# A change to a kernel

A Trainium2 kernel in raw Bass. Each change is traced through the code before it is run; then its result is given, and at the end why.

## The inputs

From the reference program:

~~~python
kernel_name = 'mk_gnn_ffn_d1_gnn_r8_54cc2d'
~~~

The reference program's inputs, by name, type and shape:

~~~text
x: float32 [12500, 256]
src: int32 [212500]
dst: int32 [212500]
edge_weight: float32 [212500]
L0_gnn_W: float32 [256, 256]
L0_gnn_b: float32 [256]
L0_ffn_gate_w: float32 [256, 8]
L0_ffn_gate_b: float32 [8]
L0_ffn_W1: float32 [8, 256, 512]
L0_ffn_b1: float32 [8, 512]
L0_ffn_W2: float32 [8, 512, 256]
L0_ffn_b2: float32 [8, 256]
~~~

## The kernel

This version passes the check below. Parts that the changes do not touch are left out, as marked.

~~~python
from contextlib import ExitStack
from dataclasses import dataclass, field
import concourse.bass as bass
from concourse import mybir
F32 = mybir.dt.float32
I32 = mybir.dt.int32
ALU = mybir.AluOpType
ACT = mybir.ActivationFunctionType
AX = mybir.AxisListType
P = 128
N, D = 12500, 256
E_EDGES = 212500
NX, H = 8, 512
KD = D // P
KH = H // P
EPS = 1e-5
CG = 8
GROUP = CG * P
NG = -(-E_EDGES // GROUP)
assert NG % 2 == 0
NCH = NG * CG
W = 80
WG = 64
MAX_WINDOWS = NG + N // WG + 1
R = 3
NT = -(-N // P)
LAST = N - (NT - 1) * P
NPAD = NT * P
RING = 16
# ... lines 30 to 51 stand in the diff
LBLOCKS = [(b, min(LB, LJ - b)) for b in range(0, LJ, LB)]
# ... lines 53 to 62 stand in the diff
        g += 1
    return g
@dataclass
class Turn:
    gather: int = -1
    sums: int = -1
    add: int = -1
# ... lines 70 to 73 left out
    choose: int = -1
    place: int = -1
    refill: int = -1
# ... lines 77 to 89 stand in the diff
        if with_sums:
            t.gather = tau if tau < NG else -1
            t.sums = tau - 1 if 0 <= tau - 1 < NG else -1
            t.add = tau - 2 if 0 <= tau - 2 < NG else -1
        busy = with_sums and tau < NG
        if lin < NT:
            ready = (tau - 2 >= group_of_tile(lin) + (1 if busy else 0)) if with_sums else lin in refill_at
# ... lines 97 to 110 left out
        for k in range(NK):
            end = PARTS[k][1] - 1
# ... lines 113 to 121 left out
        for _ in range(2 if busy else 4):
# ... lines 123 to 128 left out
        waiting = open_to - item_next
        n_steps = (1 + (waiting > 6 and tau % 2 == 0)) if busy else 3
        for _ in range(n_steps):
            entering = -1
            if item_next < open_to:
                entering = item_next
                item_next += 1
            step = (*seq, entering)
            if any(i >= 0 for i in step):
                t.steps.append(step)
            seq = [*seq[1:], entering]
        if turns and 0 <= turns[-1].linear < NT - XB:
# ... lines 141 to 149 stand in the diff
    return sum(t.linear >= 0 for t in PLAN[:g + 2])
for _g in range(NG):
    assert PER_GROUP * _g + BAND + W <= (RING + freed_before(_g)) * P
for _turn in PLAN:
    if _turn.linear >= 0:
        assert group_of_tile(_turn.linear) <= PLAN.index(_turn) - 2
# ... lines 156 to 161 stand in the diff
    with ExitStack() as s:
        sb = lambda name, shape, dt=F32: s.enter_context(nc.sbuf_tensor(name, shape, dt))
        ring = lambda name, n, shape, dt=F32: [sb(f"{name}{i}", shape, dt) for i in range(n)]
        sem = lambda name: s.enter_context(nc.semaphore(name))
        sems = lambda name, n: [sem(f"{name}{i}") for i in range(n)]
        B_SUM, B_TURN, B_XI, B_H, B_HT, B_Y, B_NODE, B_GATE = [
            s.enter_context(nc.psum_tensor(f"bank{i}", [P, 512], F32)) for i in range(8)]
        acc = sb("acc", [P, KD, RCOLS + W])
        w1, w2 = sb("w1", [P, NX, KD, H]), sb("w2", [P, NX, KH, D])
        b1T, b2B = sb("b1T", [P, NX * KH]), sb("b2B", [P, NX, D])
        gnn_wT, gnn_bB = sb("gnn_wT", [P, KD, D]), sb("gnn_bB", [P, D])
# ... lines 173 to 183 stand in the diff
        in_win, sums_n = sb("in_win", [P, CG]), sb("sums_n", [W, D])
        pre_rows = [a[:, 2 * i:2 * i + 2].rearrange("p e k n -> p (e k n)").rearrange("p (j f) -> p j f", f=D) for a in (w1, w2) for i in range(NX // 2)]
        pre_bn, pre_mv = ring("pre_bn", 2, [P, LB, 6]), ring("pre_mv", 2, [P, LB, 2])
        pre_std, pre_rstd, pre_shift = (sb(n, [P, LBUF, LB]) for n in ("pre_std", "pre_rstd", "pre_shift"))
        eps = sb("eps", [P, 1])
        x_t = ring("x_t", XB, [P, D])
        bn6, mv2 = sb("bn6", [P, 6]), sb("mv2", [P, 2])
        rstd, shift = ring("rstd", XB, [P, 1]), ring("shift", XB, [P, 1])
        var_n, half_n, guess_n, square_n, root_n = (sb(n, [P, 1]) for n in ("var_n", "half_n", "guess_n", "square_n", "root_n"))
        xs = sb("xs", [P, XR, XW])
        xs_i = xs[:].bitcast(I32)
        xnT = sb("xnT", [P, KD, P])
        prob, prob2, mask1, mask2, cand, both, pos = (sb(n, [P, NTM, NX]) for n in ("prob", "prob2", "mask1", "mask2", "cand", "both", "pos"))
        count_et, upto_et = sb("count_et", [P, NX * NTM]), sb("upto_et", [P, NX * NTM])
        keep_et = {n: sb(f"keep_et{n}", [P, NX * n]) for n in sorted(set(SIZES))}
# ... lines 199 to 215 stand in the diff
        set_zero, set_iota, set_rest, dve_set, flag_set, pre_step = sem("set_zero"), sem("set_iota"), sem("set_rest"), sem("dve_set"), sem("flag_set"), sem("pre_step")
        pre_in, pre_out = sems("pre_in", LBUF), sems("pre_out", LBUF)
        pre_stats, pre_aggr, pre_root, pre_inv, pre_coef, pre_norm = (
            sem("pre_stats"), sem("pre_aggr"), sem("pre_root"), sem("pre_inv"), sem("pre_coef"), sem("pre_norm"))
        rows_in, spread_ready = sems("rows_in", R), sem("spread_ready")
        summed, sums_n_ready, sums_turned, added, zeroed, folded = (
            sem("summed"), sem("sums_n_ready"), sem("sums_turned"), sem("added"), sem("zeroed"), sem("folded"))
        x_in, x_biased, lin_summed, x1_ready, x1_out = sems("x_in", XB), sem("x_biased"), sem("lin_summed"), sem("x1_ready"), sems("x1_out", XB)
        ln_stats, ln_aggr, ln_root, coef_ready, xn_ready = sem("ln_stats"), sem("ln_aggr"), sem("ln_root"), sem("coef_ready"), sem("xn_ready")
        xn_turned, xnT_ready, logits_done = sem("xn_turned"), sem("xnT_ready"), sem("logits_done")
# ... lines 226 to 234 stand in the diff
        block = s.enter_context(nc.Block())
        in_idx = [xs_i[:, q, 0:CG] for q in range(2)]
        def tile(t):
            return acc[:, :, t % RING * P:(t % RING + 1) * P]
        def valid_rows(t):
            return LAST if t == NT - 1 else P
# ... lines 241 to 248 left out
        def wait_sent(eng, k):
            eng.wait_ge(sent[k], 32 * SIZES[k])
        def part_of_item(i):
            return min(k for k in range(NK) if i < sure_items(k))
        def slot_runs(k):
            t0, t1 = PARTS[k]
            cut = min(t1, (t0 // XR + 1) * XR)
            return [(t0, cut - t0)] + ([(cut, t1 - cut)] if cut < t1 else [])
        @block.gpsimd
        def _(pool):
# ... lines 259 to 265 stand in the diff
                    pool.indirect_dma_start(rows[q][:, c, :], None, xhat,
                                            bass.IndirectOffsetOnAxis(ap=src_t[:, g * CG + c:g * CG + c + 1], axis=0)).then_inc(rows_in[q], 16)
            pool.wait_ge(set_zero, 1)
            pool.affine_select(out=ident[:], in_=ident[:], compare_op=ALU.not_equal, fill=1.0, base=0,
                               pattern=[[-1, P]], channel_multiplier=1)
# ... lines 271 to 278 stand in the diff
                           allow_small_or_imprecise_dtypes=True).then_inc(set_rest, 1)
            pool.wait_ge(src_in, 16)
            for q in range(LBUF):
# ... lines 282 to 284 left out
            def send(t):
                k, n = PART_OF[t], valid_rows(t)
                pool.wait_ge(routed, k + 1)
# ... lines 288 to 303 stand in the diff
                        if t.gather >= R:
                            pool.wait_ge(summed, t.gather - R + 1)
                        gather(t.gather, t.gather % R)
# ... lines 307 to 314 stand in the diff
                        pool.wait_ge(idx_ready, v * 2 + q - 1)
                        pool.sem_inc(rows_begun, 1)
                        for c in range(CG):
                            pool.indirect_dma_start(
                                rows[q][:, c, :], None, xhat,
                                bass.IndirectOffsetOnAxis(ap=in_idx[q][:, c:c + 1], axis=0)).then_inc(rows_in[q], 16)
            either(pool, turns, general)
        @block.sync
        def _(sp):
            def load_rows(b):
# ... lines 325 to 328 left out
                if b == NLB - 1:
                    sp.dma_start(pre_rows[q][0:LREST, n, :], x[P * LJ:N]).then_inc(pre_in[q], 16)
            def store_rows(b):
# ... lines 332 to 334 left out
                if b == NLB - 1:
                    sp.dma_start(xhat[P * LJ:N], pre_rows[q][0:LREST, n, :]).then_inc(pre_out[q], 16)
            for b in range(4):
                load_rows(b)
# ... lines 339 to 345 stand in the diff
                load_rows(b)
            for to, a in ((gnn_wT[:], gnn_wT_in), (gnn_bB[:], gnn_b.partition_broadcast(P))):
                sp.dma_start(to, a).then_inc(node_params, 16)
            for to, a in ((gate_wS[:], gate_w), (gate_bB[:], gate_b.partition_broadcast(P))):
                sp.dma_start(to, a).then_inc(gate_params, 16)
            def load_x(t):
                n = valid_rows(t)
                if t >= XB:
                    sp.wait_ge(xn_ready, t - XB + 1)
                    sp.wait_ge(x1_out[t % XB], 16 * (t // XB))
                sp.dma_start(x_t[t % XB][0:n, :], x[t * P:t * P + n, :]).then_inc(x_in[t % XB], 16)
            for b in range(NLB):
                store_rows(b)
                if b + LBUF - 2 >= LBUF and b + LBUF - 2 < NLB:
                    load_rows(b + LBUF - 2)
# ... lines 361 to 375 stand in the diff
            def load_xi(i):
                k = part_of_item(i)
# ... lines 378 to 389 stand in the diff
                sp.dma_start(tile(t), sums_d[:, :, t * P:(t + 1) * P]).then_inc(refilled[t % 4], 16)
            def turns(plan, fast):
                for t in plan:
                    if t.refill >= 0:
# ... lines 394 to 409 stand in the diff
                cols, size = KD * (RCOLS + W), KD * (NPAD + WG)
                n = 0
                for c0 in range(0, size, cols):
# ... lines 413 to 417 left out
                with sp.Fori(0, NG // 2) as v:
                    for q in range(2):
# ... lines 420 to 422 left out
                        base = sp.value_load(base_i[:, bass.ds(g, 1)], min_val=0, max_val=N - 1)
                        with sp.Fori(w0, w_end) as w:
                            at = nc.s_assert_within(base + (w - w0) * WG, 0, NPAD,
                                                    skip_runtime_bounds_check_because="the window holds a node below N")
                            here = sums_d[:, :, bass.ds(at, WG)]
                            sp.wait_ge(win_stored, w * 16 + 16)
                            sp.dma_start(win_sums, here).then_inc(win_loaded, 16)
                            sp.wait_ge(win_added, w + 1)
                            sp.dma_start(here, win_sums).then_inc(win_stored, 16)
# ... lines 432 to 435 left out
        def _(pe):
            pe.wait_ge(set_rest, 1)
            pe.wait_ge(dve_set, 1)
# ... lines 439 to 445 left out
            def sums(g):
                q = g % R
                pe.wait_ge(rows_in[q], 16 * CG * (g // R + 1))
# ... lines 449 to 494 left out
            def turn_xi(i):
                pe.wait_ge(xi_in[i % XI], 16 * (i // XI + 1))
                if i:
                    pe.wait_ge(xiT_ready, i)
                for b in range(KD):
                    done = nc.tensor.transpose(B_XI[:, b * P:(b + 1) * P], xi[i % XI][:, b * P:(b + 1) * P], ident[:])
                done.then_inc(xi_turned, 1)
            def up(i):
                if i == 0:
                    pe.wait_ge(w_in, 16 * 2 * NX)
                pe.wait_ge(listed, part_of_item(i) + 1)
                e = pe.value_load(item_e[:, i:i + 1], min_val=0, max_val=NX - 1)
                pe.wait_ge(xiT_ready, i + 1)
                if i:
                    pe.wait_ge(h_ready, i)
# ... lines 510 to 512 left out
                done.then_inc(h_summed, 1)
            def turn_h(i):
                pe.wait_ge(h_ready, i + 1)
                if i:
                    pe.wait_ge(hT_ready, i)
                for j in range(KH):
                    done = nc.tensor.transpose(B_HT[:, j * P:(j + 1) * P], h_sb[i % 2][:, j * P:(j + 1) * P], ident[:])
                done.then_inc(h_turned, 1)
            def down(i):
                e = pe.value_load(item_e[:, i:i + 1], min_val=0, max_val=NX - 1)
                pe.wait_ge(hT_ready, i + 1)
                if i:
                    pe.wait_ge(y_ready, i)
# ... lines 526 to 528 left out
                done.then_inc(y_summed, 1)
# ... lines 530 to 539 left out
            def turns(plan, fast):
# ... lines 541 to 560 left out
            def general():
                with pe.Fori(0, NG // 2) as v:
                    for q in range(2):
                        w0 = pe.value_load(win_start[:, bass.ds(v * 2 + q, 1)], min_val=0, max_val=MAX_WINDOWS)
                        w_end = pe.value_load(win_start[:, bass.ds(v * 2 + q + 1, 1)], min_val=1, max_val=MAX_WINDOWS)
                        with pe.Fori(w0, w_end) as w:
                            pe.wait_ge(rows_in[q], v * (16 * CG) + 16 * CG)
# ... lines 568 to 575 left out
        def _(act):
# ... lines 577 to 586 left out
            act.wait_ge(dve_set, 1)
# ... lines 588 to 600 left out
            act.dma_start(b2B[:].rearrange("p e f -> p (e f)"), b2.rearrange("e f -> (e f)").partition_broadcast(P)).then_inc(b2_in, 16)
            act.dma_start(b1T[:], b1_in).then_inc(b1_in_sem, 16)
            def copy_sums(g):
# ... lines 604 to 606 left out
                nc.scalar.activation(sums_n[:], B_SUM[0:W, 0:D], ACT.Copy).then_inc(sums_n_ready, 1)
            def normalise(t):
                if t >= XR:
                    wait_sent(act, PART_OF[t - XR])
                act.wait_ge(coef_ready, t + 1)
                nc.scalar.activation(xs[:, t % XR, 0:D], x_t[t % XB][:], ACT.Identity,
                                     bias=shift[t % XB][:], scale=rstd[t % XB][:]).then_inc(xn_ready, 1)
            def copy_xnT(t):
# ... lines 615 to 617 left out
                nc.scalar.activation(xnT[:].rearrange("p k n -> p (k n)"), B_GATE[:, D:2 * D], ACT.Copy).then_inc(xnT_ready, 1)
            def exponent(k):
                act.wait_ge(exp_ready, k + 1)
                nc.scalar.activation(prob[:, 0:SIZES[k], :], prob[:, 0:SIZES[k], :], ACT.Exp).then_inc(exp_done, 1)
            def copy_xiT(i):
                act.wait_ge(xi_turned, i + 1)
                if i >= 2:
                    act.wait_ge(h_summed, i - 1)
                nc.scalar.activation(xiT[i % 2][:].rearrange("p k n -> p (k n)"), B_XI[:, 0:D], ACT.Copy).then_inc(xiT_ready, 1)
            def copy_h(i):
                act.wait_ge(h_summed, i + 1)
                if i >= 2:
                    act.wait_ge(h_turned, i - 1)
                nc.scalar.activation(h_sb[i % 2][:], B_H[:], ACT.Copy).then_inc(h_ready, 1)
            def gelu(i):
                if i == 0:
                    act.wait_ge(b1_in_sem, 16)
                act.wait_ge(listed, part_of_item(i) + 1)
                e = act.value_load(item_e[:, i:i + 1], min_val=0, max_val=NX - 1)
                act.wait_ge(h_turned, i + 1)
                if i >= 2:
                    act.wait_ge(y_summed, i - 1)
# ... lines 640 to 642 left out
                done.then_inc(hT_ready, 1)
# ... lines 644 to 648 left out
            def turns(plan, fast):
# ... lines 650 to 667 left out
            def general():
                with act.Fori(1, NG // 2) as v:
                    for q in range(2):
                        act.wait_ge(win_group, v * 2 + q - 1)
                        nc.scalar.activation(in_idx[q], src_t[:, bass.ds((v * 2 + q) * CG, CG)], ACT.Copy).then_inc(idx_ready, 1)
            either(act, turns, general)
# ... lines 674 to 682 stand in the diff
                nc.vector.memset(keep_et[n][:], 1.0)
            nc.vector.memset(blank[:], 0.0).then_inc(dve_set, 1)
            pre = [0]
            def first_then(instruction):
                instruction.then_inc(pre_step, 1)
                pre[0] += 1
                dve.wait_ge(pre_step, pre[0])
            dve.wait_ge(base_in, 16)
            dve.wait_ge(last_in, 16)
            dve.wait_ge(set_iota, 1)
            first_then(nc.vector.tensor_copy(base_f[:], base_i[:]))
# ... lines 694 to 722 stand in the diff
                q, (_, n) = b % LBUF, LBLOCKS[b]
                some = [(P, j) for j in range(n)] + ([(LREST, n)] if b == NLB - 1 else [])
                dve.wait_ge(pre_in[q], 16 * (b // LBUF + 1 + (b == NLB - 1)))
# ... lines 726 to 734 left out
            def coefficients(b):
# ... lines 736 to 741 left out
                nc.vector.scalar_tensor_tensor(pre_shift[:, q, :], pre_mv[b % 2][:, :, 0], -1.0, pre_rstd[:, q, :],
                                               op0=ALU.mult, op1=ALU.mult).then_inc(pre_coef, 1)
# ... lines 744 to 755 left out
            def add_group(g, n_clear):
                at = dve.value_load(base_m[:, g:g + 1], min_val=0, max_val=RCOLS - 1)
                here = acc[:, :, bass.ds(at, W)]
# ... lines 759 to 763 left out
                nc.vector.tensor_tensor(here, here, B_TURN[:, 0:KD * W].rearrange("p (k w) -> p k w", k=KD),
                                        op=ALU.add).then_inc(added, 1)
            def fold(m, n_added):
                dve.wait_ge(added, n_added)
                nc.vector.tensor_tensor(acc[:, :, 0:W], acc[:, :, 0:W], acc[:, :, RCOLS:], op=ALU.add).then_inc(folded, 1)
                dve.wait_ge(folded, m)
                nc.vector.memset(acc[:, :, RCOLS:], 0.0)
            def add_x(t):
# ... lines 772 to 774 left out
                dve.wait_ge(x_in[b], 16 * (t // XB + 1))
                nc.vector.tensor_tensor(x_t[b][:], x_t[b][:], gnn_bB[:], op=ALU.add).then_inc(x_biased, 1)
            def node(t, fast):
# ... lines 778 to 780 left out
                nc.vector.tensor_tensor(x_t[b][:], x_t[b][:], B_NODE[:, 0:D], op=ALU.add).then_inc(x1_ready, 1)
# ... lines 782 to 784 left out
                nc.vector.bn_stats(bn6[:], x_t[b][:]).then_inc(ln_stats, 1)
# ... lines 786 to 796 left out
                nc.vector.scalar_tensor_tensor(shift[b][:], mv2[:, 0:1], -1.0, rstd[b][:], op0=ALU.mult, op1=ALU.mult).then_inc(coef_ready, 1)
            steps = [0]
            def then(instruction):
                instruction.then_inc(route_step, 1)
                steps[0] += 1
                dve.wait_ge(route_step, steps[0])
            def per_tile(a, n):
                return a[:, 0:n].unsqueeze(2).to_broadcast([P, n, NX])
            def per_expert(a, n):
                return a[:].unsqueeze(1).to_broadcast([P, n, NX])
            def softmax(k):
                n, t1 = SIZES[k], PARTS[k][1]
                pr = prob[:, 0:n, :]
                dve.wait_ge(logits_done, t1)
# ... lines 811 to 813 left out
                nc.vector.tensor_tensor(pr, pr, per_tile(top, n), op=ALU.subtract).then_inc(exp_ready, 1)
            def choose(k):
                n, t1 = SIZES[k], PARTS[k][1]
# ... lines 817 to 821 left out
                for mk, of in ((m1, pr), (m2, p2)):
# ... lines 823 to 827 left out
                    if of is pr:
                        then(nc.vector.scalar_tensor_tensor(p2, m1, -2.0, pr, op0=ALU.mult, op1=ALU.add))
                if t1 == NT:
                    for mk in (m1, m2):
                        then(nc.vector.tensor_scalar(mk[:, n - 1, :], mk[:, n - 1, :], valid[:], None, op0=ALU.mult))
                nc.vector.tensor_tensor(bo, m1, m2, op=ALU.add).then_inc(mask_ready, 1)
                dve.wait_ge(mask_ready, k + 1)
# ... lines 835 to 841 stand in the diff
                m1, m2, cd, bo, ps = (a[:, 0:n, :] for a in (mask1, mask2, cand, both, pos))
                counts, upto = count_et[:, 0:NX * n], upto_et[:, 0:NX * n]
                end_old, end = queue_end[k % 2], queue_end[1 - k % 2]
                by_expert = lambda a: a.rearrange("p (e t) -> p e t", e=NX)
                dve.wait_ge(ranked, k + 1)
                then(nc.vector.tensor_copy(by_expert(counts), B_GATE[:, n * NX:2 * n * NX].rearrange("p (t e) -> p e t", e=NX)))
                then(nc.vector.tensor_tensor_scan(upto, keep_et[n][:], counts, 0.0, op0=ALU.mult, op1=ALU.add))
                then(nc.vector.tensor_tensor(end[:], end_old[:], by_expert(upto)[:, :, n - 1], op=ALU.add))
                then(nc.vector.tensor_tensor(upto, upto, counts, op=ALU.subtract))
                then(nc.vector.tensor_tensor(ps, by_expert(upto).rearrange("p e t -> p t e"), per_expert(end_old, n), op=ALU.add))
                nc.vector.tensor_tensor(ps, ps, B_GATE[:, 0:n * NX].rearrange("p (t e) -> p t e", e=NX), op=ALU.add).then_inc(gate_free, 1)
                dve.wait_ge(gate_free, k + 1)
# ... lines 854 to 874 stand in the diff
                for e in range(NX - 1):
# ... lines 876 to 886 stand in the diff
                    then(nc.vector.tensor_tensor(item_f[:, here], item_f[:, here], item_t[:, here], op=ALU.add))
                else:
                    then(nc.vector.tensor_copy(item_f[:, here], item_new[:, here]))
                then(nc.vector.tensor_copy(item_b[:, here], item_f[:, here]))
                nc.vector.tensor_scalar(item_e[:, here], item_b[:, here], BLOCKS.bit_length() - 1, None,
                                        op0=ALU.arith_shift_right).then_inc(listed, 1)
            def result(i):
                if i == 0:
                    dve.wait_ge(b2_in, 16)
# ... lines 896 to 908 stand in the diff
                for t in plan:
                    if t.add >= 0:
                        add_group(t.add, n_clear)
# ... lines 912 to 917 left out
                    for a, _, _, _ in t.steps[:1]:
                        if a >= 0:
                            result(a)
# ... lines 921 to 926 stand in the diff
                        choose(t.choose)
                    if t.place >= 0:
                        place(t.place)
                    for a, _, _, _ in t.steps[1:]:
                        if a >= 0:
                            result(a)
            def general():
                dve.sem_inc(win_ready, 1)
                with dve.Fori(0, NG // 2) as v:
                    for q in range(2):
# ... lines 937 to 942 left out
                        with dve.Fori(w0, w_end) as w:
# ... lines 944 to 949 left out
                            nc.vector.tensor_scalar(in_win[:], in_win[:], float(WG), None, op0=ALU.subtract).then_inc(win_ready, 1)
                            dve.wait_ge(win_summed, w + 1)
                            dve.wait_ge(win_loaded, w * 16 + 16)
                            nc.vector.tensor_tensor(win_sums, win_sums, B_SUM[:, 0:KD * WG].rearrange("p (k w) -> p k w", k=KD),
                                                    op=ALU.add).then_inc(win_added, 1)
# ... lines 955 to 980 left out
def kernel(**inputs):
    import numpy as np
    import concourse.bacc as bacc
    from concourse.bass_utils import run_bass_kernel_spmd
    nc = bacc.Bacc("TRN2", target_bir_lowering=False, num_devices=1)
    laid = layout(inputs)
    arrays, args = {}, []
    for name in _INS:
# ... lines 989 to 994 stand in the diff
~~~

## The check

Each version is built for the chip and then run in the instruction-level simulator with its race detector on. The run must end, and the outputs must be finite and agree with the reference within bounds. A version can fail by a data race, a semaphore race, a deadlock, NaN or inf, wrong values, a read of memory that it has not written, or a refusal by the build. The simulator fills memory that was never written with NaN and refuses most reads of bytes that still belong to an earlier tile.

## Change 1, to the kernel above

~~~diff
--- before.py
+++ after.py
@@ -30,22 +30,26 @@
 RCOLS = RING * P
 BAND = 60
 PER_GROUP = N * GROUP / E_EDGES
-SIZES = (6, 8, 8, 8, 8, 8, 8, 8, 8, 6, 4, 4, 4, 4, 2, 2, 2)
+EPOCH_SIZES = ((6, 8, 8, 8), (8, 8, 8, 8), (8, 6, 4, 4), (4, 4), (2, 2, 2))
+SIZES = tuple(n for e in EPOCH_SIZES for n in e)
 assert sum(SIZES) == NT
 PARTS = [(sum(SIZES[:k]), sum(SIZES[:k + 1])) for k in range(len(SIZES))]
 PART_OF = [k for k, n in enumerate(SIZES) for _ in range(n)]
 NK = len(PARTS)
+NE = len(EPOCH_SIZES)
+EPOCH_OF = [m for m, e in enumerate(EPOCH_SIZES) for _ in e]
+EPOCH_TILES = [sum(sum(e) for e in EPOCH_SIZES[:m]) for m in range(NE + 1)]
 NTM = max(SIZES)
 XR = 16
-XW = 268
+XW = D + 2 * NX
 C_CW, C_ID = D, D + NX
 S = 16384
 BLOCKS = S // P
-DUMMY = NX * BLOCKS - 1
-NI = (2 * N + NX * (P - 1)) // P
+EPOCH_ITEMS = [(2 * (min(N, b * P) - a * P) + NX * (P - 1)) // P for a, b in zip(EPOCH_TILES, EPOCH_TILES[1:])]
+FIRST_ITEM = [sum(EPOCH_ITEMS[:m]) for m in range(NE + 1)]
+NI = FIRST_ITEM[-1]
 XI = 6
 XB = 3
-OUT_ROWS = N + P
 LB = 8
 LJ = N // P
 LREST = N - LJ * P
@@ -53,10 +57,18 @@
 NLB = len(LBLOCKS)
 LBUF = 8
 MAGIC = 0x5F3759DF
+def ends_epoch(k):
+    return k == NK - 1 or EPOCH_OF[k + 1] != EPOCH_OF[k]
+def starts_epoch(k):
+    return k == 0 or EPOCH_OF[k - 1] != EPOCH_OF[k]
 def sure_items(k):
-    return NI if k == NK - 1 else max(0, (2 * PARTS[k][1] * P - NX * (P - 1)) // P)
+    m = EPOCH_OF[k]
+    if ends_epoch(k):
+        return FIRST_ITEM[m + 1]
+    return FIRST_ITEM[m] + max(0, (2 * (PARTS[k][1] - EPOCH_TILES[m]) * P - NX * (P - 1)) // P)
 def most_items(k):
-    return NI if k == NK - 1 else 2 * PARTS[k][1]
+    m = EPOCH_OF[k]
+    return FIRST_ITEM[m + 1] if ends_epoch(k) else FIRST_ITEM[m] + 2 * (PARTS[k][1] - EPOCH_TILES[m])
 def group_of_tile(t):
     g = 0
     while g < NG - 1 and PER_GROUP * (g + 1) - BAND < (t + 1) * P:
@@ -77,13 +89,15 @@
     sends: list = field(default_factory=list)
     steps: list = field(default_factory=list)
     results: list = field(default_factory=list)
+    fetches: list = field(default_factory=list)
+    combines: list = field(default_factory=list)
 def plan(with_sums):
     turns = []
     seq = [-1, -1, -1]
     lin = gate = tau = 0
     part_done, sent_at = {}, {}
     soft_at, choose_at, place_at = {}, {}, {}
-    send_next, item_next, step_no = 0, 0, 0
+    send_next, item_next, fetch_next, result_at = 0, 0, 0, {}
     lin_at, gate_at, refill_at = {}, {}, {}
     while True:
         t = Turn()
@@ -141,9 +155,18 @@
             t.load_x = turns[-1].linear + XB
         if turns:
             t.results = [s[0] for s in turns[-1].steps if s[0] >= 0]
+            t.combines = turns[-1].fetches
+        for i in t.results:
+            result_at[i] = tau
+        for _ in range(1 if busy else 2):
+            if fetch_next < NT:
+                m = EPOCH_OF[PART_OF[fetch_next]]
+                if result_at.get(FIRST_ITEM[m + 1] - 1, tau) < tau - (1 if busy else 0):
+                    t.fetches.append(fetch_next)
+                    fetch_next += 1
         turns.append(t)
         tau += 1
-        if t.results and t.results[-1] == NI - 1:
+        if t.combines and t.combines[-1] == NT - 1:
             return turns
 PLAN, PLAN_GENERAL = plan(True), plan(False)
 def freed_before(g):
@@ -156,6 +179,9 @@
 def build(nc, x, src, dst, wgt_in, first, last, gnn_wT_in, gnn_b, gate_w, gate_b, w1_in, b1_in, w2_in, b2, out):
     slots = nc.dram_tensor("slots", (NX * S, XW), F32, kind="Internal").ap()
     sums_d = nc.dram_tensor("sums_d", (P, KD, NPAD + WG), F32, kind="Internal").ap()
+    results = nc.dram_tensor("results", (2 * NPAD + 2 * NX * P, D), F32, kind="Internal").ap()
+    result_pairs = results[0:2 * NPAD].rearrange("(c n) f -> n c f", c=2)
+    x1_d = nc.dram_tensor("x1_d", (N, D), F32, kind="Internal").ap()
     xhat = nc.dram_tensor("xhat", (N, D), F32, kind="Internal").ap()
     blocks = slots.rearrange("(n p) f -> n p f", p=P)
     x_main, xhat_main = (a[0:P * LJ].rearrange("(p j) f -> p j f", p=P) for a in (x, xhat))
@@ -173,11 +199,11 @@
         gate_wS, gate_bB = sb("gate_wS", [P, KD, NX]), sb("gate_bB", [P, NX])
         ident, below, ones = sb("ident", [P, P]), sb("below", [P, P]), sb("ones", [P, P])
         iota_w, part_iota, valid = sb("iota_w", [P, W]), sb("part_iota", [P, 1]), sb("valid", [P, 1])
-        rev, id_base = sb("rev", [P, NX]), sb("id_base", [P, XR], I32)
+        rev, id_base, id_t = sb("rev", [P, NX]), sb("id_base", [P, NTM]), sb("id_t", [P, NTM])
+        result_i = ring("result_i", 2, [P, 1], I32)
         src_t, dst_rel, wgt = sb("src_t", [P, NCH], I32), sb("dst_rel", [P, NCH]), sb("wgt", [P, NCH])
-        base_b = sb("base_b", [P, NG], I32)
         base_i, base_m, last_i, base_f = sb("base_i", [1, NG], I32), sb("base_m", [1, NG], I32), sb("last_i", [1, NG], I32), sb("base_f", [1, NG])
-        win_start, wins_i, wins_f, iota_g = sb("win_start", [1, NG + 1], I32), sb("wins_i", [1, NG], I32), sb("wins_f", [1, NG]), sb("iota_g", [1, NG])
+        win_start = sb("win_start", [1, NG + 1], I32)
         flags, wide_f, wide = sb("flags", [1, 8]), sb("wide_f", [1, 1]), sb("wide", [1, 1], I32)
         rows = ring("rows", R, [P, CG, D])
         spread = ring("spread", 2, [P, CG, W])
@@ -199,17 +225,19 @@
         top, top_r, slot_f = sb("top", [P, NTM]), sb("top_r", [P, NTM]), sb("slot_f", [P, NTM, 2])
         slot_i = sb("slot_i", [P, NT, 2], I32)
         queue_end = ring("queue_end", 2, [P, NX])
-        end_i, up_i, block_i = sb("end_i", [1, NX], I32), sb("up_i", [1, NX], I32), sb("block_i", [1, NX], I32)
+        round_i, end_i, up_i, block_i = sb("round_i", [P, NX], I32), sb("end_i", [1, NX], I32), sb("up_i", [1, NX], I32), sb("block_i", [1, NX], I32)
         block_f = ring("block_f", 2, [1, NX])
         new_n, upto_n, off, off_step = sb("new_n", [1, NX]), ring("upto_n", 2, [1, NX]), sb("off", [1, NX]), sb("off_step", [1, NX])
         item_iota, item_f = sb("item_iota", [1, NI]), sb("item_f", [1, NI])
-        item_new, item_t = sb("item_new", [1, NI]), sb("item_t", [1, NI])
+        item_new, item_t, item_e_f = sb("item_new", [1, NI]), sb("item_t", [1, NI]), sb("item_e_f", [1, NI])
         item_b, item_e = sb("item_b", [1, NI], I32), sb("item_e", [1, NI], I32)
         blank = sb("blank", [P, XW])
-        blank_i = blank[:].bitcast(I32)
+        got, res = ring("got", 2, [P, 2, D]), ring("res", 2, [P, D])
         xi = ring("xi", XI, [P, XW])
-        xi_i = [a[:].bitcast(I32) for a in xi]
+        empty = xi[0]
         xiT, h_sb, hT, y_sb = ring("xiT", 2, [P, KD, P]), ring("h_sb", 2, [P, H]), ring("hT", 2, [P, KH, P]), ring("y_sb", 2, [P, D])
+        base_b = hT[0][:].rearrange("p k n -> p (k n)")[:, 0:NG].bitcast(I32)
+        wins_i, wins_f, iota_g = h_sb[0][0:1, 0:NG].bitcast(I32), h_sb[0][0:1, NG:2 * NG], h_sb[1][0:1, 0:NG]
         win_sums = xiT[0][:, :, 0:WG]
         src_in, edges_in, base_in, last_in, wgt_loaded = sem("src_in"), sem("edges_in"), sem("base_in"), sem("last_in"), sem("wgt_loaded")
         node_params, gate_params, w_in, b2_in, b1_in_sem = sem("node_params"), sem("gate_params"), sem("w_in"), sem("b2_in"), sem("b1_in")
@@ -226,9 +254,10 @@
         exp_ready, exp_done, mask_ready, ranked, gate_free, routed, listed, route_step = (
             sem("exp_ready"), sem("exp_done"), sem("mask_ready"), sem("ranked"), sem("gate_free"), sem("routed"), sem("listed"), sem("route_step"))
         sent, blank_out, tails_in = sems("sent", NK), sem("blank_out"), sem("tails_in")
-        xi_in, xi_turned, xiT_ready, h_summed, h_ready, h_turned, hT_ready, y_summed, y_biased, y_ready, result_in = (
+        xi_in, xi_turned, xiT_ready, h_summed, h_ready, h_turned, hT_ready, y_summed, y_biased, y_ready, y_out, result_i_ready = (
             sems("xi_in", XI), sem("xi_turned"), sem("xiT_ready"), sem("h_summed"), sem("h_ready"), sem("h_turned"), sem("hT_ready"),
-            sem("y_summed"), sem("y_biased"), sem("y_ready"), sem("result_in"))
+            sem("y_summed"), sem("y_biased"), sem("y_ready"), sems("y_out", 2), sem("result_i_ready"))
+        got_in, res_in, half_added, res_ready, res_out = sems("got_in", 2), sems("res_in", 2), sem("half_added"), sem("res_ready"), sems("res_out", 2)
         idx_ready, rows_begun, win_ready, win_spread, win_summed, win_loaded, win_added, win_stored, win_group, cleared = (
             sem("idx_ready"), sem("rows_begun"), sem("win_ready"), sem("win_spread"), sem("win_summed"), sem("win_loaded"), sem("win_added"), sem("win_stored"), sem("win_group"), sem("cleared"))
         refilled = sems("refilled", 4)
@@ -259,7 +288,7 @@
             nc.gpsimd.memset(ones[:], 1.0)
             nc.gpsimd.memset(ident[:], 0.0).then_inc(set_zero, 1)
             nc.gpsimd.iota(iota_w[:], pattern=[[1, W]], base=0, channel_multiplier=0, allow_small_or_imprecise_dtypes=True)
-            nc.gpsimd.iota(iota_g[:], pattern=[[1, NG]], base=0, channel_multiplier=0,
+            nc.gpsimd.iota(iota_g, pattern=[[1, NG]], base=0, channel_multiplier=0,
                            allow_small_or_imprecise_dtypes=True).then_inc(set_iota, 1)
             def gather(g, q):
                 for c in range(CG):
@@ -271,8 +300,8 @@
             pool.affine_select(out=below[:], in_=ones[:], compare_op=ALU.is_gt, fill=0.0, base=0,
                                pattern=[[1, P]], channel_multiplier=-1)
             nc.gpsimd.iota(part_iota[:], pattern=[[0, 1]], base=0, channel_multiplier=1, allow_small_or_imprecise_dtypes=True)
+            nc.gpsimd.iota(id_base[:], pattern=[[P, NTM]], base=0, channel_multiplier=1, allow_small_or_imprecise_dtypes=True)
             nc.gpsimd.iota(rev[:], pattern=[[-1, NX]], base=NX, channel_multiplier=0, allow_small_or_imprecise_dtypes=True)
-            nc.gpsimd.iota(id_base[:], pattern=[[P, XR]], base=0, channel_multiplier=1)
             nc.gpsimd.iota(queue_end[0][:], pattern=[[S, NX]], base=0, channel_multiplier=0, allow_small_or_imprecise_dtypes=True)
             nc.gpsimd.iota(block_f[0][:], pattern=[[BLOCKS, NX]], base=0, channel_multiplier=0, allow_small_or_imprecise_dtypes=True)
             nc.gpsimd.iota(item_iota[:], pattern=[[1, NI]], base=0, channel_multiplier=0,
@@ -288,16 +317,10 @@
                 for c in range(2):
                     pool.indirect_dma_start(slots, bass.IndirectOffsetOnAxis(ap=slot_i[0:n, t, c:c + 1], axis=0),
                                             xs[0:n, t % XR, :], None).then_inc(sent[k], 16)
-            def add_result(i, k_new):
-                if k_new:
-                    t1 = PARTS[part_of_item(i)][1]
-                    for b in range(XB):
-                        pool.wait_ge(x1_out[b], 16 * len(range(b, t1, XB)))
+            def scatter_result(i):
                 pool.wait_ge(y_ready, i + 1)
-                if i:
-                    pool.wait_ge(result_in, 16 * i)
-                pool.indirect_dma_start(out, bass.IndirectOffsetOnAxis(ap=xi_i[i % XI][:, C_ID:C_ID + 1], axis=0),
-                                        y_sb[i % 2][:], None, compute_op=ALU.add).then_inc(result_in, 16)
+                pool.indirect_dma_start(results, bass.IndirectOffsetOnAxis(ap=result_i[i % 2][:], axis=0),
+                                        y_sb[i % 2][:], None).then_inc(y_out[i % 2], 16)
             def turns(plan, fast):
                 for t in plan:
                     if t.gather >= 2:
@@ -307,8 +330,7 @@
                     for u in t.sends:
                         send(u)
                     for i in t.results:
-                        add_result(i, i == 0 or part_of_item(i) != part_of_item(i - 1))
-                pool.wait_ge(result_in, 16 * NI)
+                        scatter_result(i)
             def general():
                 with pool.Fori(1, NG // 2) as v:
                     for q in range(2):
@@ -339,7 +361,7 @@
             sp.dma_start(base_i[:], first).then_inc(base_in, 16)
             sp.dma_start(last_i[:], last).then_inc(last_in, 16)
             sp.dma_start(dst_rel[:].bitcast(I32), dst).then_inc(edges_in, 16)
-            sp.dma_start(base_b[:], first.rearrange("o g -> (o g)").partition_broadcast(P)).then_inc(edges_in, 16)
+            sp.dma_start(base_b, first.rearrange("o g -> (o g)").partition_broadcast(P)).then_inc(edges_in, 16)
             sp.dma_start(wgt[:], wgt_in).then_inc(wgt_loaded, 16)
             sp.dma_start(src_t[:], src).then_inc(src_in, 16)
             for b in range(4, LBUF):
@@ -361,15 +383,15 @@
             for t in range(XB):
                 load_x(t)
             sp.wait_ge(dve_set, 2)
-            sp.dma_start(blocks[DUMMY], blank[:]).then_inc(blank_out, 16)
-            sp.dma_start(out[N:OUT_ROWS, :], blank[:, 0:D]).then_inc(blank_out, 16)
-            sp.wait_ge(blank_out, 32)
+            for e in range(NX):
+                sp.dma_start(blocks[(e + 1) * BLOCKS - 1], empty[:]).then_inc(blank_out, 16)
+            sp.wait_ge(blank_out, 16 * NX)
             def store_x1(t):
                 n = valid_rows(t)
                 sp.wait_ge(x1_ready, t + 1)
-                sp.dma_start(out[t * P:t * P + n, :], x_t[t % XB][0:n, :]).then_inc(x1_out[t % XB], 16)
-            def fill_tails():
-                sp.wait_ge(routed, NK)
+                sp.dma_start(x1_d[t * P:t * P + n, :], x_t[t % XB][0:n, :]).then_inc(x1_out[t % XB], 16)
+            def fill_tails(k):
+                sp.wait_ge(routed, k + 1)
                 for e in range(NX):
                     at = sp.value_load(end_i[:, e:e + 1], min_val=0, max_val=NX * S - 2 * P)
                     sp.dma_start(slots[bass.ds(at, P), :], blank[:]).then_inc(tails_in, 16)
@@ -378,12 +400,27 @@
                 if i == 0 or part_of_item(i - 1) != k:
                     sp.wait_ge(listed, k + 1)
                     wait_sent(sp, k)
-                    if k == NK - 1:
-                        sp.wait_ge(tails_in, 16 * NX)
+                    if ends_epoch(k):
+                        sp.wait_ge(tails_in, 16 * NX * (EPOCH_OF[k] + 1))
                 if i >= XI:
-                    sp.wait_ge(result_in, 16 * (i - XI + 1))
-                at = sp.value_load(item_b[:, i:i + 1], min_val=0, max_val=DUMMY)
+                    sp.wait_ge(y_ready, i - XI + 1)
+                at = sp.value_load(item_b[:, i:i + 1], min_val=0, max_val=NX * BLOCKS - 1)
                 sp.dma_start(xi[i % XI][:], blocks[bass.ds(at, 1)].rearrange("o p f -> p (o f)")).then_inc(xi_in[i % XI], 16)
+            def load_results(t, first):
+                n, b = valid_rows(t), t % 2
+                if first:
+                    last = FIRST_ITEM[EPOCH_OF[PART_OF[t]] + 1]
+                    for q in range(2):
+                        sp.wait_ge(y_out[q], 16 * len(range(q, last, 2)))
+                sp.wait_ge(x1_out[t % XB], 16 * (t // XB + 1))
+                if t >= 2:
+                    sp.wait_ge(res_out[b], 16 * (t // 2))
+                sp.dma_start(res[b][0:n, :], x1_d[t * P:t * P + n, :]).then_inc(res_in[b], 16)
+                sp.dma_start(got[b][0:n], result_pairs[t * P:t * P + n]).then_inc(got_in[b], 16)
+            def store_out(t):
+                n, b = valid_rows(t), t % 2
+                sp.wait_ge(res_ready, t + 1)
+                sp.dma_start(out[t * P:t * P + n, :], res[b][0:n, :]).then_inc(res_out[b], 16)
             def refill(t):
                 if t >= 4:
                     sp.wait_ge(lin_summed, t - 3)
@@ -394,16 +431,19 @@
                         refill(t.refill)
                     if t.load_x >= 0:
                         load_x(t.load_x)
+                    for u in t.fetches:
+                        load_results(u, u in EPOCH_TILES)
                     for step in t.steps:
                         if step[3] >= 0:
                             load_xi(step[3])
+                    for u in t.combines:
+                        store_out(u)
                     if t.linear >= 0:
                         store_x1(t.linear)
-                    if t.place == NK - 1:
-                        fill_tails()
-                for b in range(XB):
-                    sp.wait_ge(x1_out[b], 16 * len(range(b, NT, XB)))
-                sp.wait_ge(result_in, 16 * NI)
+                    if t.place >= 0 and ends_epoch(t.place):
+                        fill_tails(t.place)
+                for b in range(2):
+                    sp.wait_ge(res_out[b], 16 * (NT // 2))
             def general():
                 clear = acc[:].rearrange("p k n -> p (k n)")
                 flat = sums_d.rearrange("p k n -> p (k n)")
@@ -674,9 +714,10 @@
         @block.vector
         def _(dve):
             nc.vector.memset(eps[:], EPS)
-            nc.vector.memset(xs[:, :, C_ID + 1:], 0.0)
             nc.vector.memset(acc[:], 0.0)
             nc.vector.memset(item_f[:], 0.0)
+            for a in got + res:
+                nc.vector.memset(a[:], 0.0)
             for a in pre_mv:
                 nc.vector.memset(a[:], 1.0)
             for n in keep_et:
@@ -694,29 +735,32 @@
             nc.vector.tensor_scalar(base_m[:], base_i[:], RCOLS - 1, None, op0=ALU.bitwise_and)
             nc.vector.memset(win_start[:, 0:1], 0)
             first_then(nc.vector.tensor_tensor(last_i[:], last_i[:], base_i[:], op=ALU.subtract))
-            first_then(nc.vector.tensor_copy(wins_f[:], last_i[:]))
-            first_then(nc.vector.tensor_reduce(flags[:, 0:1], wins_f[:], axis=AX.X, op=ALU.max))
-            first_then(nc.vector.scalar_tensor_tensor(base_f[:], iota_g[:], -PER_GROUP, base_f[:], op0=ALU.mult, op1=ALU.add))
+            first_then(nc.vector.tensor_copy(wins_f, last_i[:]))
+            first_then(nc.vector.tensor_reduce(flags[:, 0:1], wins_f, axis=AX.X, op=ALU.max))
+            first_then(nc.vector.scalar_tensor_tensor(base_f[:], iota_g, -PER_GROUP, base_f[:], op0=ALU.mult, op1=ALU.add))
             nc.vector.tensor_reduce(flags[:, 1:2], base_f[:], axis=AX.X, op=ALU.max)
             first_then(nc.vector.tensor_reduce(flags[:, 2:3], base_f[:], axis=AX.X, op=ALU.min))
             nc.vector.tensor_scalar(flags[:, 3:4], flags[:, 0:1], float(W), None, op0=ALU.is_ge)
             nc.vector.tensor_scalar(flags[:, 4:5], flags[:, 1:2], float(BAND), None, op0=ALU.is_gt)
             first_then(nc.vector.tensor_scalar(flags[:, 5:6], flags[:, 2:3], float(-BAND), None, op0=ALU.is_lt))
             first_then(nc.vector.tensor_reduce(wide_f[:], flags[:, 3:6], axis=AX.X, op=ALU.max))
-            nc.vector.tensor_scalar(wins_i[:], last_i[:], WG.bit_length() - 1, None, op0=ALU.arith_shift_right)
+            nc.vector.tensor_scalar(wins_i, last_i[:], WG.bit_length() - 1, None, op0=ALU.arith_shift_right)
             first_then(nc.vector.tensor_copy(wide[:], wide_f[:]))
             dve.wait_ge(set_rest, 1)
-            first_then(nc.vector.tensor_scalar(wins_f[:], wins_i[:], 1.0, None, op0=ALU.add))
-            first_then(nc.vector.tensor_tensor_scan(base_f[:], acc[0:1, 0, 0:NG], wins_f[:], 0.0, op0=ALU.add, op1=ALU.add))
+            first_then(nc.vector.tensor_scalar(wins_f, wins_i, 1.0, None, op0=ALU.add))
+            first_then(nc.vector.tensor_tensor_scan(base_f[:], acc[0:1, 0, 0:NG], wins_f, 0.0, op0=ALU.add, op1=ALU.add))
             nc.vector.tensor_copy(win_start[:, 1:NG + 1], base_f[:])
             nc.vector.tensor_scalar(valid[:], part_iota[:], float(LAST), None, op0=ALU.is_lt)
             for n in keep_et:
                 nc.vector.memset(keep_et[n][:, 0::n], 0.0)
-            nc.vector.tensor_scalar(blank_i[:, C_ID:C_ID + 1], id_base[:, 0:1], N, None, op0=ALU.add).then_inc(dve_set, 1)
+            first_then(nc.vector.scalar_tensor_tensor(blank[:, C_ID:], id_base[:, 0:NX], float(2 * NPAD), blank[:, C_ID:],
+                                                      op0=ALU.add, op1=ALU.add))
+            nc.vector.memset(empty[:, 0:C_ID], 0.0)
+            nc.vector.tensor_scalar(empty[:, C_ID:], blank[:, C_ID:], float(NX * P), None, op0=ALU.add).then_inc(dve_set, 1)
             dve.wait_ge(edges_in, 32)
             first_then(nc.vector.tensor_tensor(dst_rel[:].rearrange("p (g c) -> p g c", c=CG),
                                                dst_rel[:].bitcast(I32).rearrange("p (g c) -> p g c", c=CG),
-                                               base_b[:].unsqueeze(2).to_broadcast([P, NG, CG]), op=ALU.subtract))
+                                               base_b.unsqueeze(2).to_broadcast([P, NG, CG]), op=ALU.subtract))
             dve.sem_inc(flag_set, 1)
             dve.wait_ge(wgt_loaded, 16)
             def moments(b):
@@ -835,7 +879,9 @@
                 for t0, m in slot_runs(k):
                     a, b = t0 - PARTS[k][0], t0 % XR
                     nc.vector.tensor_tensor(xs[:, b:b + m, C_CW:C_CW + NX], prob[:, a:a + m, :], both[:, a:a + m, :], op=ALU.mult)
-                    nc.vector.tensor_scalar(xs_i[:, b:b + m, C_ID], id_base[:, 0:m], float(t0 * P), None, op0=ALU.add)
+                    then(nc.vector.tensor_scalar(id_t[:, 0:m], id_base[:, 0:m], float(t0 * P), None, op0=ALU.add))
+                    then(nc.vector.scalar_tensor_tensor(xs[:, b:b + m, C_ID:C_ID + NX], mask2[:, a:a + m, :], float(NPAD), per_tile(id_t, m),
+                                                        op0=ALU.mult, op1=ALU.add))
             def place(k):
                 n = SIZES[k]
                 t0, t1 = PARTS[k]
@@ -854,21 +900,30 @@
                 for c, mk in enumerate((m1, m2)):
                     then(nc.vector.tensor_tensor(cd, mk, ps, op=ALU.mult))
                     then(nc.vector.tensor_reduce(slot_f[:, 0:n, c], cd, axis=AX.X, op=ALU.add))
-                if k == NK - 1:
+                if ends_epoch(k):
+                    if EPOCH_OF[k]:
+                        dve.wait_ge(tails_in, 16 * NX * EPOCH_OF[k])
                     nc.vector.tensor_copy(end_i[:], end[0:1, :])
                 nc.vector.tensor_copy(slot_i[:, t0:t1, :], slot_f[:, 0:n, :]).then_inc(routed, 1)
+                if ends_epoch(k):
+                    dve.wait_ge(routed, k + 1)
+                    then(nc.vector.tensor_scalar(round_i[:], end[:], float(P - 1), None, op0=ALU.add))
+                    then(nc.vector.tensor_scalar(round_i[:], round_i[:], -P, None, op0=ALU.bitwise_and))
+                    then(nc.vector.tensor_copy(end[:], round_i[:]))
                 list_items(k, end)
             def list_items(k, end):
-                lo, hi = (sure_items(k - 1) if k else 0), most_items(k)
+                lo, hi = (FIRST_ITEM[EPOCH_OF[k]] if starts_epoch(k) else sure_items(k - 1)), most_items(k)
                 here = slice(lo, hi)
                 fb, fb_old, up, up_old = block_f[1 - k % 2], block_f[k % 2], upto_n[k % 2], upto_n[1 - k % 2]
-                then(nc.vector.tensor_scalar(up_i[:], end[0:1, :], float(P - 1 if k == NK - 1 else 0), None, op0=ALU.add))
+                then(nc.vector.tensor_copy(up_i[:], end[0:1, :]))
                 then(nc.vector.tensor_scalar(block_i[:], up_i[:], P.bit_length() - 1, None, op0=ALU.arith_shift_right))
                 then(nc.vector.tensor_copy(fb[:], block_i[:]))
                 then(nc.vector.tensor_tensor(new_n[:], fb[:], fb_old[:], op=ALU.subtract))
                 then(nc.vector.tensor_tensor_scan(up[:], ones[0:1, 0:NX], new_n[:], 0.0, op0=ALU.mult, op1=ALU.add))
-                if k:
+                if not starts_epoch(k):
                     then(nc.vector.tensor_scalar(up[:], up[:], up_old[:, NX - 1:NX], None, op0=ALU.add))
+                elif k:
+                    then(nc.vector.tensor_scalar(up[:], up[:], float(FIRST_ITEM[EPOCH_OF[k]]), None, op0=ALU.add))
                 then(nc.vector.tensor_tensor(off[:], fb[:], up[:], op=ALU.subtract))
                 then(nc.vector.tensor_tensor(off_step[:, 0:NX - 1], off[:, 1:NX], off[:, 0:NX - 1], op=ALU.subtract))
                 then(nc.vector.tensor_scalar(item_new[:, here], item_iota[:, here], off[:, 0:1], None, op0=ALU.add))
@@ -876,11 +931,14 @@
                     then(nc.vector.tensor_scalar(item_t[:, here], item_iota[:, here], up[:, e:e + 1], off_step[:, e:e + 1],
                                                  op0=ALU.is_ge, op1=ALU.mult))
                     then(nc.vector.tensor_tensor(item_new[:, here], item_new[:, here], item_t[:, here], op=ALU.add))
-                if k == NK - 1:
-                    then(nc.vector.tensor_scalar(item_t[:, here], item_iota[:, here], up[:, NX - 1:NX], float(2 * DUMMY), op0=ALU.is_ge, op1=ALU.mult))
+                if ends_epoch(k):
+                    then(nc.vector.tensor_scalar(item_t[:, here], item_iota[:, here], up[:, NX - 1:NX], None, op0=ALU.subtract))
+                    then(nc.vector.tensor_scalar(item_e_f[:, here], item_t[:, here], 0.0, None, op0=ALU.is_ge))
+                    then(nc.vector.tensor_scalar(item_t[:, here], item_t[:, here], float(BLOCKS), float(BLOCKS - 1), op0=ALU.mult, op1=ALU.add))
+                    then(nc.vector.tensor_tensor(item_t[:, here], item_t[:, here], item_new[:, here], op=ALU.subtract))
+                    then(nc.vector.tensor_tensor(item_t[:, here], item_t[:, here], item_e_f[:, here], op=ALU.mult))
                     then(nc.vector.tensor_tensor(item_new[:, here], item_new[:, here], item_t[:, here], op=ALU.add))
-                    then(nc.vector.tensor_scalar(item_new[:, here], item_new[:, here], float(DUMMY), None, op0=ALU.min))
-                if k:
+                if not starts_epoch(k):
                     then(nc.vector.tensor_tensor(item_new[:, here], item_new[:, here], item_f[:, here], op=ALU.subtract))
                     then(nc.vector.scalar_tensor_tensor(item_t[:, here], item_iota[:, here], up_old[:, NX - 1:NX], item_new[:, here],
                                                         op0=ALU.is_ge, op1=ALU.mult))
@@ -896,13 +954,21 @@
                 dve.wait_ge(listed, part_of_item(i) + 1)
                 e = dve.value_load(item_e[:, i:i + 1], min_val=0, max_val=NX - 1)
                 if i >= 2:
-                    dve.wait_ge(result_in, 16 * (i - 1))
+                    dve.wait_ge(y_out[i % 2], 16 * (i // 2))
+                nc.vector.tensor_copy(result_i[i % 2][:], xi[i % XI][:, bass.ds(e + C_ID, 1)]).then_inc(result_i_ready, 1)
                 dve.wait_ge(y_summed, i + 1)
                 nc.vector.tensor_tensor(y_sb[i % 2][:], B_Y[:, 0:D], b2B[:, bass.ds(e, 1), :].rearrange("p o f -> p (o f)"),
                                         op=ALU.add).then_inc(y_biased, 1)
                 dve.wait_ge(y_biased, i + 1)
                 nc.vector.tensor_scalar(y_sb[i % 2][:], y_sb[i % 2][:], xi[i % XI][:, bass.ds(e + C_CW, 1)], None,
                                         op0=ALU.mult).then_inc(y_ready, 1)
+            def combine(t):
+                b = t % 2
+                dve.wait_ge(res_in[b], 16 * (t // 2 + 1))
+                dve.wait_ge(got_in[b], 16 * (t // 2 + 1))
+                nc.vector.tensor_tensor(res[b][:], res[b][:], got[b][:, 0, :], op=ALU.add).then_inc(half_added, 1)
+                dve.wait_ge(half_added, t + 1)
+                nc.vector.tensor_tensor(res[b][:], res[b][:], got[b][:, 1, :], op=ALU.add).then_inc(res_ready, 1)
             def turns(plan, fast):
                 steps[0] = 0
                 n_clear = 0
@@ -921,6 +987,8 @@
                     if t.linear >= 0:
                         node(t.linear, fast)
                         n_clear += fast
+                    for u in t.combines:
+                        combine(u)
                     if t.softmax >= 0:
                         softmax(t.softmax)
                     if t.choose >= 0:
@@ -989,6 +1057,6 @@
         a = np.ascontiguousarray(laid[name])
         arrays["in_" + name] = a
         args.append(nc.dram_tensor("in_" + name, a.shape, mybir.dt.from_np(a.dtype), kind="ExternalInput").ap())
-    out = nc.dram_tensor("out_nodes", (OUT_ROWS, D), F32, kind="ExternalOutput").ap()
+    out = nc.dram_tensor("out_nodes", (N, D), F32, kind="ExternalOutput").ap()
     build(nc, *args, out)
-    return run_bass_kernel_spmd(nc, [arrays], core_ids=[0]).results[0]["out_nodes"][:N]
+    return run_bass_kernel_spmd(nc, [arrays], core_ids=[0]).results[0]["out_nodes"]
~~~

### Trace

1. Hunks in order.
 - Constants: EPOCH_SIZES gives 17 parts in 5 epochs. XW goes 268 to 272. EPOCH_ITEMS, FIRST_ITEM, `sure_items` and `most_items` become per epoch.
 - Plan: `fetches`, `combines`.
 - DRAM: `results`, `x1_d`.
 - SBUF: `id_base` float, `id_t`, `result_i`, `round_i`, `item_e_f`, `got`, `res`; `empty` aliases xi[0], `base_b` hT[0], `wins_*` and `iota_g` h_sb.
 - Semaphores: `y_out`, `result_i_ready`, `got_in`, `res_in`, `half_added`, `res_ready`, `res_out`; `result_in` goes.
 - Pool: `scatter_result` replaces the accumulating scatter.
 - Sync: eight empty blocks, `fill_tails(k)` per epoch, `load_xi`, `load_results`, `store_out`.
 - Vector: set-up, ids in `choose`, rounding in `place`, `list_items`, `result`, `combine`.
 - Output is [N, D].

2. Counts. Epoch tiles are 30, 32, 22, 8, 6. Items: (7680+1016)//128 = 67; 9208//128 = 71; 6648//128 = 51; 3064//128 = 23; the last epoch has 724 nodes, 2464//128 = 19. FIRST_ITEM = 0, 67, 138, 189, 212, 231.

3. SBUF space, since growth is about 4.8 KB.
 - acc 17024, w1+w2 65536, b1T to gate 11488, ident to result_i 1968, edge tables 19968, base arrays to wide 4204, rows+spread 29696: 149884.
 - in_win to the LayerNorm scalars 5488, xs 17408, xnT 1024, routing tensors to off_step 4272: 178076.
 - Items 7*924 = 6468, blank 1088, got+res 6144, xi 6528, xiT to y_sb 12288: 210592.
 - The Trainium skill gives about 208 KiB = 212992. About 2400 bytes remain, so the sum fits if padding of small tensors is modest.

4. Do the aliases clash? `base_b` uses 208 of hT[0]'s 512 columns; its last reader is the DVE subtraction in set-up. hT[0] is next written by `gelu(0)` after `listed`, incremented later by DVE. `wins_f` ends at column 416 of 512 in h_sb[0], and `iota_g` is read after `set_iota`. h_sb is rewritten only after item 0 passes PE, which needs `listed`. `empty` is read by eight DMAs and `sp.wait_ge(blank_out, 16 * NX)` precedes `load_xi(0)`. All close.

5. Are the ids sound? `id_base` is 128j+p for j<8, NTM = 8. Blank ids run from 25088 to 26111 and empty ids from 26112 to 27135; `results` has 27136 rows. `mask2*NPAD + id_t` separates first and second choice. XW = 272 is 256+8+8 and `choose` writes all 16 extra columns, so the removed memset leaves no hole. The float values stay below 2^24. `empty[:, 0:C_ID]` covers the weight columns. Good.

6. Do the item lists hold? After rounding, each epoch starts on a block. `up` starts at FIRST_ITEM and `off = fb - up` maps index to block. Surplus items are x = index-up, at most 7 per epoch (67-60; 19-12), giving blocks 128x+127 and expert x, within 8. `round_i` uses int32 AND with -128, the same operand kind as `base_m`; a negative immediate is a minor risk.

7. Result pipeline. `result_i[i%2]` is written after `y_out[i % 2] >= 16*(i//2)`: at i=2 that is 16, item 0's scatter. The copy precedes the y_biased and y_ready instructions on the FIFO Vector queue, with a wait between, so pool's `y_ready` wait covers it. `load_xi` waits `y_ready` i-5, after the last reader of that slot. Scatters in flight are i and i-1; those name distinct rows.

8. Combine. t=0: y_out waits of 16*34 and 16*33 cover 67 items. t=2 waits res_out[0] 16. The end waits 16*49 for each half. `got` has two plane reads before `res_ready`, hence before res_out. The y_out and x1_out waits order the DRAM reads. It closes.

9. Does `load_xi` still wait for every send it reads? It waits only at the first item of a part: `if i == 0 or part_of_item(i - 1) != k:` then `wait_sent(sp, k)`, which is `sent[k] >= 32*SIZES[k]`. Each part has its own semaphore. In `load_xi` an earlier part's own semaphore is waited only if that part owns an item. Under the old formula part 0 had 4 items, and a 2-tile part advanced by about 4, so every part had one.
 - New: sure(11) = 189. Part 12 has 4 tiles: (2*4*128-1016)//128 = 8//128 = 0, so sure(12) = 189.
 - No i satisfies 189 <= i < 189. Item 189 has `part_of_item` = 13 and waits sent[13], never sent[12].
 - Part 14: (512-1016) is negative, 0; part 15: 8//128 = 0. Item 212 has part 16; sent[14] and sent[15] are not waited.

10. Does another wait close this? `normalise(t)` waits the part of t-16; the largest t is 97, so tile 81, part 11. Parts 12, 14 and 15 are never reached. `routed` orders only the issue of sends. tails_in counts the tail DMAs alone. The Trainium skill's DMA page says two DMAs are not ordered by the same queue or engine, only by the completion semaphore. So no wait on part 12's own `sent[12]` stands before item 189's read of `blocks[...]`.

11. Tails against the next epoch. `fill_tails(k)` writes 128 rows from the unrounded end, for example from row 100 of a block to row 99 of the next. The next epoch's queue starts at that next block, so its sends write the same rows. `send` waits only `routed`. `place` waits tails_in only `if ends_epoch(k)`, so first parts such as k=4 or k=14 do not. A chain through `load_xi` (which waits tails_in) and a later DVE result may order k=4, about 17 turns later, but for the 2-tile part 14 only about 4 turns lie between. The plan's left-out lines decide whether that chain exists, so this is a second possible overlap.

12. Deadlock: SP's `fill_tails` waits `routed` from the same turn's place, and the DVE tails_in wait refers to the previous epoch. `store_out` follows the loads DVE needs that turn. None found.

13. Weighing. Values should be right on a usual schedule, since sends are issued turns before the loads. The missing waits on `sent[12]`, `sent[14]` and `sent[15]` are independent of timing, and a detector that follows addresses of indirect scatters into DRAM may report them. The doubt is whether it follows indirect DRAM writes closely. The forecast is a data race on `slots`.

Verdict before the run: it fails with a data race (chance of passing: 37 in 100).

### Result

The version deadlocked.

~~~text
DeadlockException: Deadlock detected!
simulate(): machine quiescent with 5 timeline(s) still parked — deadlock:
  Core 0: SP waits for an instruction of its own.
  The program has branches, so an instruction said to be still to come may never run.
  Core 0: SP is stuck at I-12964 (DMACopy, kernel.py:418): res_out0 (Sem216) is 496 and must be >= 512. SP I-13016 (DMACopy, kernel.py:423) would add 16, but comes 20 instructions after this wait, on the same engine; 66 more instructions would add to it.
  Core 0: PL is stuck at I-6733 (RegisterMove, just before kernel.py:322): y_ready (Sem206) is 197 and must be >= 198. DVE I-100598 (TensorScalarPtr, kernel.py:963) would add 1, but comes 3 instructions after I-124256, where DVE is stuck; 264 more instructions would add to it.
  Core 0: DVE is stuck at I-124256 (FusedRegOps, just before kernel.py:960): y_summed (Sem204) is 197 and must be >= 198. PE I-38414 (Matmult, kernel.py:567) would add 1, but comes 27 instructions after I-38341, where PE is stuck; 264 more instructions would add to it.
  Core 0: PE is stuck at I-38341 (EventSemaphore, just before kernel.py:540): xi_in0 (Sem192) is 528 and must be >= 544. SP I-12984 (DMACopy, kernel.py:408) would add 16, but comes 9 instructions after I-12964, where SP is stuck; 44 more instructions would add to it.
  Core 0: ACT is stuck at I-69935 (EventSemaphore, just before kernel.py:666): xi_turned (Sem198) is 198 and must be >= 199. PE I-38343 (Matmult, kernel.py:540) would add 1, but comes 2 instructions after I-38341, where PE is stuck; 263 more instructions would add to it.
~~~

## Trying a fix

SP is stuck in `load_results(64)`: 512 is `16 * (t // 2)` for t = 64, so `res_out0` must count the stores of tiles 0 to 62, and 496 is those up to 60. The missing 16 come from `store_out(62)`, 20 instructions later on SP itself. After the busy turns, `range(1 if busy else 2)` fetches pairs. Tiles 62 and 63 open an epoch, so they load freely; one turn later SP runs `t.fetches` (64, 65) before `t.combines` (62, 63), and the two halves need exactly those stores. PE then lacks item 198, whose load follows, and ACT, DVE and PL wait behind it. SP must store before it reloads. Storing after `load_xi` is safest. A deeper ring would exceed the space. `PLAN_GENERAL` shares this loop.

~~~diff
--- before.py
+++ after.py
@@ -432,6 +432,4 @@
                     if t.load_x >= 0:
                         load_x(t.load_x)
-                    for u in t.fetches:
-                        load_results(u, u in EPOCH_TILES)
                     for step in t.steps:
                         if step[3] >= 0:
@@ -439,4 +437,6 @@
                     for u in t.combines:
                         store_out(u)
+                    for u in t.fetches:
+                        load_results(u, u in EPOCH_TILES)
                     if t.linear >= 0:
                         store_x1(t.linear)
~~~

Tiles 62 and 63 are now stored before 64 and 65 reload their buffers. `combine` needs only the previous turn's loads, and `store_out` keeps its place after `load_xi`, so no new wait cycle appears; counts and space stay the same. The main risk is hidden behind the deadlock: the unwaited sends of parts 12, 14 and 15, or the tails against a next epoch. Item 189 was already loaded without a report, which makes a pass somewhat likelier. Chance of passing: 66 in 100.

The patched version failed with a data race.

~~~text
RaceCondition: Single-core race (core 0)
READ(xi2) without proper synchronization with prior op WRITE(xi2) that updates xi_in2 to 576, but this READ only waited on xi_in2 >= 560. The prior op is SDMA packets on HWDGE queue of SP (qSPDynamicHW) engines 0,1,2,3,4,5,6,7,8,9,10,11,12,13,14,15 (#744 on engine 0).
Prior Instruction I-13424 :  SP DMACopy out=[dt.float32@xi2_set:[[272, 128], [1, 272]], R64[SP_bcreg0_lo:SP_bcreg0_hi]] in=[dt.float32@slots_set:R[SP_tmp_13422][[272, 128], [1, 272]], R64[SP_bcreg0_lo:SP_bcreg0_hi]] queue=qSPDynamicHW mode=Copy oob_is_err=True cce_op=AluOpType.bypass single_packet=False ant_dge_precooked=True  update:S[xi_in2]+=16
Current Instruction I-101455 : DVE TensorCopy out=[dt.int32@result_i0_set:[[1, 128], [1, 1]]] in=[dt.float32@xi2_set:R[DVE_tmp_101460][[272, 128], [1, 1]]]  update:S[result_i_ready]++1
~~~

### A second try, on top of the first

The deadlock is gone: SP now loads item 212, past where it stuck, and a second fault shows that the first one hid. `xi_in2` at 576 is the 36th load of `xi[2]`, so item 2 + 6*35 = 212, the first of the last epoch; 560 reaches only item 206. The reader is DVE's copy into `result_i[0]` in `result(212)`. Change 1 placed that new copy before `dve.wait_ge(y_summed, i + 1)`. Item 211's `y_summed` shows `xi` of item 212 loaded only if PE turned it earlier; at an epoch's start the pipeline likely has a gap. Step 7 checked the copy's later readers, not its input. The copy must follow item i's `y_summed`, behind which stands PE's `xi_in` wait in `turn_xi(i)`. The weight read already does.

~~~diff
--- before.py
+++ after.py
@@ -956,6 +956,6 @@
                 if i >= 2:
                     dve.wait_ge(y_out[i % 2], 16 * (i // 2))
+                dve.wait_ge(y_summed, i + 1)
                 nc.vector.tensor_copy(result_i[i % 2][:], xi[i % XI][:, bass.ds(e + C_ID, 1)]).then_inc(result_i_ready, 1)
-                dve.wait_ge(y_summed, i + 1)
                 nc.vector.tensor_tensor(y_sb[i % 2][:], B_Y[:, 0:D], b2B[:, bass.ds(e, 1), :].rearrange("p o f -> p (o f)"),
                                         op=ALU.add).then_inc(y_biased, 1)
~~~

The copy now follows a chain from the load through `turn_xi(i)`, `up`, `turn_h` and `down` to `y_summed`, for even and odd items. It still stands behind the `y_out` wait and before `y_biased` and `y_ready`, so scatter and reload are ordered as before; no count, space or wait is added. `load_xi` still does not wait for the `sent` semaphores of step 9, but items 189 and 212 were loaded without a report. Wrong values or a late race remain possible. Chance of passing: 80 in 100.

The patched version passed the check.

The run confirms both reorderings together; the second was never run alone, and the patched version was not run on a chip. Both cure their faults. They give up the reloads' early start in SP's turn and the id copy's overlap with PE's `down(i)`. The first try's pairs (62, 63) and (64, 65) also rest on plan lines that are left out. The message shows only that tile 64's load stood in front of the store that it needed. The second try's pipeline gap is a guess at left-out plan lines. Its "must" is too strict: the copy needs some wait that leads back to item i's load, and a wait of DVE for `xi_turned` to reach i + 1 would serve as well. `load_xi` still waits on no `sent` of parts 12, 14 and 15.

## Why change 1 failed

Two rules decide the case. A queue blocked in a wait never reaches its own later increment. Before tile 64 every load found the store that it needed already issued, as with one fetch per turn or at an epoch's first pair. A chip would hang too, since the wait sits on the issuing sequencer, as the Trainium skill's DMA page says.

The second: a reader of data that a DMA from SP loads, as here, needs a chain of waits back to a full count that shows that this data has landed, also as that page says. Where PE had turned the item before finishing an earlier one, the previous `y_summed` gave that chain.

The trace in hindsight. Step 12 is wrong: "`store_out` follows the loads DVE needs that turn. None found." It checked that `combine` gets its loads, but not what the loads wait for. Step 8 tried only t=0 and t=2 and never ran a turn with two fetches, so its "It closes." is false. The printed `range(1 if busy else 2)`, the two buffers, `res_out[b], 16 * (t // 2)` and the order of the two loops in SP's `turns` show the cycle.

Step 7 also closed too soon. It never asked what orders the `result_i` copy's read of `xi`, and the second run reported exactly that read.

Step 9's arithmetic recounts correctly: parts 12, 14 and 15 own no item. The patched version keeps those lines and the tail lines of step 11, and the check reported neither. The verdict named a data race on `slots`; the check met a deadlock, then a race on `xi`. Whether the printed gaps can hurt a chip is not settled by that pass.

To carry over. When a plan feeds a two-slot buffer, run by hand a turn that fills both slots, and check that the store freeing each slot is issued on that queue before the load that waits for it. For each new read of a loaded buffer, name the wait before it that leads back to that load.
